# A change to a kernel

A Trainium2 kernel in Tile for eight cores. Each change is traced through the code before it is run; then its result is given, and at the end why.

## The inputs

From the reference program:

~~~python
kernel_name = 'mk_macaron_d1_jaxref_r4_a3cb0b'
~~~

The reference program's inputs, by name, type and shape, before any split over the cores:

~~~text
L0_attn_x: bfloat16 [2, 2048, 256]
L0_attn_Wq: bfloat16 [256, 256]
L0_attn_bq: bfloat16 [256]
L0_attn_Wk: bfloat16 [256, 1024]
L0_attn_bk: bfloat16 [1024]
L0_attn_Wv: bfloat16 [256, 1024]
L0_attn_bv: bfloat16 [1024]
L0_attn_Wo: bfloat16 [1024, 256]
L0_attn_bo: bfloat16 [256]
L0_attn_Wc: bfloat16 [16, 64]
L0_ffn_W_r: bfloat16 [256, 256]
L0_ffn_W_k: bfloat16 [256, 256]
L0_ffn_W_v: bfloat16 [256, 256]
L0_ffn_mu_r: bfloat16 [256]
L0_ffn_mu_k: bfloat16 [256]
~~~

## The kernel

This version passes the check below.

~~~python
import numpy as np
from concourse import bass, mybir
bf16 = mybir.dt.bfloat16
f32 = mybir.dt.float32
AF = mybir.ActivationFunctionType
OP = mybir.AluOpType
ALL = ("core_a", "core_b", "hbm")
G8 = [list(range(8))]
EPS = 1e-5
def input_shard_spec():
    return {
        "L0_attn_x": ("core_a", None, None),
        "L0_attn_Wq": (None, ALL),
        "L0_attn_bq": (ALL,),
        "L0_attn_Wk": (None, ALL),
        "L0_attn_bk": (ALL,),
        "L0_attn_Wv": (None, ALL),
        "L0_attn_bv": (ALL,),
    }
def _select_table():
    t = np.zeros((8, 32, 8), np.float32)
    for c in range(8):
        b, r = divmod(c, 4)
        for i in range(4):
            k = 4 * i + r - 1
            if k >= 0:
                t[c, k, i] = 1.0
                t[c, 8 * (k // 4) + 4 * b + k % 4, 4 + i] = 1.0
    return t
def kernel(tc, ins, outs):
    nc = tc.nc
    x = ins["L0_attn_x"]
    W = {k: ins["L0_ffn_W_" + k] for k in "rkv"}
    table = nc.inline_tensor(_select_table(), name="halo_select")
    from contextlib import ExitStack
    with ExitStack() as es:
        cst = es.enter_context(tc.sbuf_pool(name="cst", bufs=1))
        sm = es.enter_context(tc.sbuf_pool(name="sm", bufs=8))
        wk = es.enter_context(tc.sbuf_pool(name="wk", bufs=4))
        pp = es.enter_context(tc.sbuf_pool(name="pp", bufs=4))
        ps_o = es.enter_context(tc.psum_pool(name="ps_o", bufs=2))
        es_x = es.enter_context(ExitStack())
        ps_x = es_x.enter_context(tc.psum_pool(name="ps_x", bufs=5))
        es.enter_context(tc.manual_schedule(engines={mybir.EngineType.PE}))
        def const(shape, dt, name):
            return cst.tile(shape, dt, name=name)
        wld = {k: const([128, 2, 256], bf16, "wld_" + k) for k in "rkv"}
        xb = const([128, 4, 256], bf16, "xb")
        xh = const([16, 256], bf16, "xh")
        sel32 = const([32, 8], f32, "sel32")
        mu = const([128, 2, 2], bf16, "mu")
        wq = const([128, 2, 32], bf16, "wq")
        wcp = const([128, 128], bf16, "wcp")
        bqp = const([128, 1], bf16, "bqp")
        bk = const([128, 1], bf16, "bk")
        wkk = const([128, 2, 128], bf16, "wkk")
        wv = const([128, 2, 128], bf16, "wv")
        wo = const([128, 8, 256], bf16, "wo")
        bvp = const([128, 128], bf16, "bvp")
        bo = const([128, 256], bf16, "bo")
        xa = [const([128, 8, 256], bf16, f"xa{i}") for i in range(4)]
        yr = [const([128, 8, 128], bf16, f"yr{i}") for i in range(4)]
        og = [const([128, 8, 256], bf16, f"og{i}") for i in range(4)]
        hal = const([32, 256], bf16, "hal")
        qT = [[const([128, 512], bf16, f"qT{b}{i}") for i in range(4)] for b in range(2)]
        kT = [[const([128, 512], bf16, f"kT{b}{i}") for i in range(4)] for b in range(2)]
        V = [[const([128, 4, 2, 65], bf16, f"v{b}{i}") for i in range(4)] for b in range(2)]
        ident = const([128, 128], bf16, "ident")
        mhalf = const([128, 4], f32, "mhalf")
        dummy = const([128, 1], f32, "dummy")
        wz = const([128, 512], bf16, "wz")
        nc.vector.memset(wz[:], 0.0)
        nc.vector.memset(ident[:], 1.0)
        nc.vector.memset(mhalf[:], -0.5)
        nc.scalar.dma_start(out=mu[:, 1, :], in_=ins["L0_ffn_mu_k"].rearrange("(a p) -> p a", p=128))
        nc.scalar.dma_start(out=wld["k"][:], in_=W["k"].rearrange("(a p) c -> p a c", p=128))
        nc.scalar.dma_start(out=xh[:], in_=x[0].rearrange("(k p) f -> k p f", p=128)[:, 127, :])
        pid = nc.sync.partition_id()
        rr = nc.sync.snap(pid % 4) if hasattr(nc.sync, "snap") else pid % 4
        xv = x[0].rearrange("(i q p) f -> q p i f", i=4, q=4, p=128)
        nc.sync.dma_start(out=xb[:, 0, :], in_=xv[bass.ds(rr, 1), :, 0, :].rearrange("o p f -> (o p) f"))
        nc.sync.dma_start(out=sel32[:], in_=table[bass.ds(pid, 1), :, :].rearrange("o p f -> (o p) f"))
        nc.scalar.dma_start(out=mu[:, 0, :], in_=ins["L0_ffn_mu_r"].rearrange("(a p) -> p a", p=128))
        nc.scalar.dma_start(out=wld["r"][:], in_=W["r"].rearrange("(a p) c -> p a c", p=128))
        nc.scalar.dma_start(out=wld["v"][:], in_=W["v"].rearrange("(a p) c -> p a c", p=128))
        nc.sync.dma_start(out=xb[:, 1:4, :], in_=xv[bass.ds(rr, 1), :, 1:4, :].rearrange("o p i f -> (o p) i f"))
        warm_t = ps_x.tile([128, 512], f32, tag="warm", bufs=1, name="warm")
        def warm(n, cols=512, out=None):
            for _ in range(n):
                nc.tensor.matmul((warm_t[:] if out is None else out)[:, 0:cols], lhsT=wz[:, 0:128], rhs=wz[:, 0:cols], start=True, stop=True,
                                 skip_group_check=True)
        warm(8)
        nc.gpsimd.affine_select(out=ident[:], in_=ident[:], pattern=[[-1, 128]], compare_op=OP.is_equal,
                                fill=0.0, base=0, channel_multiplier=1)
        nc.gpsimd.memset(wcp[:], 0.0)
        nc.gpsimd.memset(bqp[:], 0.0)
        for b in range(2):
            for i in range(4):
                nc.gpsimd.memset(V[b][i][:, :, :, 64:65], 1.0)
        nc.scalar.activation(dummy[:], mhalf[:, 0:1], AF.Exp)
        nc.sync.dma_start(out=wkk[:], in_=ins["L0_attn_Wk"].rearrange("(a p) c -> p a c", p=128))
        nc.sync.dma_start(out=wcp[16:32, 0:64], in_=ins["L0_attn_Wc"][:, :])
        nc.sync.dma_start(out=wcp[80:96, 64:128], in_=ins["L0_attn_Wc"][:, :])
        nc.sync.dma_start(out=wq[:], in_=ins["L0_attn_Wq"].rearrange("(a p) c -> p a c", p=128))
        bq_ = ins["L0_attn_bq"].rearrange("(h p o) -> h p o", h=2, o=1)
        nc.sync.dma_start(out=bqp[0:16, :], in_=bq_[0])
        nc.sync.dma_start(out=bqp[64:80, :], in_=bq_[1])
        nc.sync.dma_start(out=bk[:], in_=ins["L0_attn_bk"].rearrange("(p o) -> p o", o=1))
        nc.sync.dma_start(out=wv[:], in_=ins["L0_attn_Wv"].rearrange("(a p) c -> p a c", p=128))
        nc.sync.dma_start(out=bvp[:], in_=ins["L0_attn_bv"][:].partition_broadcast(128))
        nc.sync.dma_start(out=wo[:], in_=ins["L0_attn_Wo"].rearrange("(a p) c -> p a c", p=128))
        nc.sync.dma_start(out=bo[:], in_=ins["L0_attn_bo"][:].partition_broadcast(128))
        cc = es.enter_context(tc.collective(
            replica_groups=G8, sems=16,
            shared_outs=[t[:] for t in xa + yr + og] + [hal[:]]))
        sems = list(cc.sems)
        def bcast(dst, src, **kw):
            s = sems.pop(0)
            inc = cc.remote_dma_broadcast_einops(dst, src, remote_sem=s, **kw)
            cc.wait_inc(s, inc, acquire=[dst])
        x_open = [True]
        early = [True]
        def psum(shape, dt, name):
            if x_open[0]:
                return ps_x.tile(shape, dt, tag="x", name=name)
            return ps_o.tile(shape, dt, tag="o", name=name)
        def copy_out(dst, src):
            if early[0]:
                nc.scalar.copy(dst, src)
            else:
                nc.vector.tensor_copy(dst, src)
        def ln_stats(src, n):
            st = sm.tile([n, 6], f32, name="st", tag="st")
            nc.vector.bn_stats(st[:], src)
            mv = sm.tile([n, 2], f32, name="mv", tag="mv")
            nc.vector.bn_aggr(mv[:], st[:])
            ve = sm.tile([n, 1], f32, name="ve", tag="ve")
            nc.vector.tensor_scalar(ve[:], mv[:, 1:2], EPS, None, op0=OP.add)
            rs = sm.tile([n, 1], f32, name="rs", tag="rs")
            if early[0]:
                nc.gpsimd.tensor_tensor(rs[:], ve[:], mhalf[:n, 0:1], op=OP.pow)
            return mv, rs, ve
        def ln_pow(st, n):
            if not early[0]:
                nc.gpsimd.tensor_tensor(st[1][:], st[2][:], mhalf[:n, 0:1], op=OP.pow)
        def ln_apply(src, dst, st):
            nc.vector.tensor_scalar(dst, src, st[0][:, 0:1], st[1][:], op0=OP.subtract, op1=OP.mult)
        def transposed(src):
            pt = psum([128, 2, 128], bf16, "ptx")
            for ct in range(2):
                nc.tensor.transpose(pt[:, ct, :], src[:, ct * 128:(ct + 1) * 128], ident[:])
            return pt
        wT = {}
        def ffn(xt, resid, out, halo=None):
            pk = psum([128, 2, 128], f32, "pk")
            for s in range(2):
                if s == 1 and halo is not None:
                    halo()
                for jt in range(2):
                    for ct in range(2):
                        nc.tensor.matmul(pk[:, jt, :], lhsT=wT["k"][s][:, ct, jt * 128:(jt + 1) * 128],
                                         rhs=xt[:, ct, 1 - s:129 - s], start=(s == 0 and jt == 0 and ct == 0),
                                         stop=(s == 1 and ct == 1), skip_group_check=True)
            rk = wk.tile([128, 2, 128], bf16, name="rk", tag="rk")
            if early[0]:
                nc.scalar.activation(rk[:], pk[:], AF.Relu)
            else:
                nc.vector.tensor_scalar(rk[:], pk[:], 0.0, None, op0=OP.max)
            pr = psum([128, 256], f32, "pr")
            n = 0
            for s in range(2):
                for ct in range(2):
                    nc.tensor.matmul(pr[:], lhsT=xt[:, ct, 1 - s:129 - s], rhs=wT["r"][s][:, ct, :],
                                     start=(n == 0), stop=(n == 3))
                    n += 1
            if early[0]:
                yield 0.8
            k2 = wk.tile([128, 2, 128], bf16, name="k2", tag="k2")
            nc.vector.tensor_tensor(k2[:], rk[:], rk[:], op=OP.mult)
            th = wk.tile([128, 256], f32, name="th", tag="th")
            nc.scalar.activation(th[:], pr[:], AF.Tanh, scale=0.5)
            if not early[0]:
                yield 0.8
            pv = psum([128, 256], f32, "pv")
            for jt in range(2):
                nc.tensor.matmul(pv[:], lhsT=k2[:, jt, :], rhs=wT["v"][:, jt, :], start=(jt == 0), stop=(jt == 1))
            if early[0]:
                yield 0.3
            u = wk.tile([128, 256], f32, name="u", tag="u")
            nc.vector.scalar_tensor_tensor(u[:], th[:], 1.0, pv[:], op0=OP.add, op1=OP.mult)
            nc.vector.tensor_tensor(out, u[:], resid, op=OP.add)
        xnh = const([16, 256], bf16, "xnh")
        xt1 = [const([128, 2, 129], bf16, f"xt1_{i}") for i in range(4)]
        x1 = [const([128, 256], f32, f"x1_{i}") for i in range(4)]
        phs = const([128, 2, 4], bf16, "phs")
        def stage1(i):
            st = ln_stats(xb[:, i, :], 128)
            yield 0
            assert early[0]
            xn = wk.tile([128, 256], bf16, name="xn", tag="xn")
            ln_apply(xb[:, i, :], xn[:], st)
            pt = transposed(xn)
            if early[0]:
                yield 0.1
            copy_out(xt1[i][:, :, 1:129], pt[:])
            nc.gpsimd.tensor_copy(xt1[i][:, :, 0:1], phs[:, :, i:i + 1])
            yield 0
            yield from ffn(xt1[i], xb[:, i, :], x1[i][:])
            st = ln_stats(x1[i][:], 128)
            yield 0
            if not early[0]:
                ln_pow(st, 128)
                yield 0
            xn2 = wk.tile([128, 256], bf16, name="xn2", tag="xn")
            ln_apply(x1[i][:], xn2[:], st)
            pt = transposed(xn2)
            if early[0]:
                yield 0.1
            xs = wk.tile([128, 2, 128], bf16, name="xs", tag="xs")
            copy_out(xs[:], pt[:])
            if not early[0]:
                yield 0
            bcast(xa[i][:], xs[:].rearrange("p a t -> p (a t)"), repeat="R p f -> S p R f")
        sel = const([32, 8], bf16, "sel")
        muf = const([128, 2, 2], f32, "muf")
        omu = const([128, 2, 2], f32, "omu")
        wT["v"] = const([128, 2, 256], bf16, "wvT")
        for k in "kr":
            wT[k] = (const([128, 2, 256], bf16, f"w{k}T1"), const([128, 2, 256], bf16, f"w{k}T2"))
        def weight_t(k):
            pt = ps_x.tile([128, 2, 256], bf16, tag="x", name="pt")
            for ct in range(2):
                for dt_ in range(2):
                    nc.tensor.transpose(pt[:, ct, dt_ * 128:(dt_ + 1) * 128],
                                        wld[k][:, dt_, ct * 128:(ct + 1) * 128], ident[:])
            return pt
        s1 = [stage1(i) for i in range(4)]
        sth = ln_stats(xh[:], 16)
        nc.vector.tensor_copy(muf[:, 1, :], mu[:, 1, :])
        nc.vector.tensor_scalar(omu[:, 1, :], mu[:, 1, :], -1.0, 1.0, op0=OP.mult, op1=OP.add)
        ptk = weight_t("k")
        for s, m_ in ((0, muf), (1, omu)):
            for ct in range(2):
                nc.scalar.activation(wT["k"][s][:, ct, :], ptk[:, ct, :], AF.Copy, scale=m_[:, 1, ct:ct + 1])
        warm(1)
        next(s1[0])
        ln_apply(xh[:], xnh[:], sth)
        nc.vector.tensor_copy(sel[:], sel32[:])
        nc.vector.tensor_copy(muf[:, 0, :], mu[:, 0, :])
        nc.vector.tensor_scalar(omu[:, 0, :], mu[:, 0, :], -1.0, 1.0, op0=OP.mult, op1=OP.add)
        ptr = weight_t("r")
        for ct in range(2):
            nc.scalar.activation(wT["r"][1][:, ct, :], ptr[:, ct, :], AF.Copy, scale=omu[:, 0, ct:ct + 1])
        ph = ps_x.tile([128, 2, 4], f32, tag="x", name="ph")
        for ct in range(2):
            nc.tensor.matmul(ph[:, ct, :], lhsT=xnh[:, ct * 128:(ct + 1) * 128], rhs=sel[0:16, 0:4],
                             start=True, stop=True)
        next(s1[0])
        nc.vector.tensor_copy(phs[:], ph[:])
        ptv = weight_t("v")
        next(s1[0])
        warm(2, 256)
        nc.vector.tensor_tensor(wT["r"][0][:], ptr[:], muf[:, 0, :].unsqueeze(2).to_broadcast([128, 2, 256]), op=OP.mult)
        nc.scalar.mul(wT["v"][:], ptv[:], 0.25)
        next(s1[1])
        next(s1[0])
        next(s1[0])
        next(s1[1])
        next(s1[1])
        wkT = const([128, 2, 128], bf16, "wkT")
        wcT = const([128, 144], bf16, "wcT")
        wko = const([128, 2, 144], bf16, "wko")
        wcomb = const([128, 2, 128], bf16, "wcomb")
        bcomb = const([128, 1], f32, "bcomb")
        bkc = const([128, 1], f32, "bkc")
        x1b = [const([128, 256], f32, f"x1b_{i}") for i in range(4)]
        def prep_q():
            nc.gpsimd.memset(wcT[:, 128:144], 0.0)
            nc.gpsimd.memset(wko[:, :, 128:144], 0.0)
            pq = psum([128, 3, 128], bf16, "pq")
            for ct in range(2):
                nc.tensor.transpose(pq[:, ct, :], wkk[:, ct, :], ident[:])
            nc.tensor.transpose(pq[:, 2, :], wcp[:], ident[:])
            nc.scalar.copy(wkT[:], pq[:, 0:2, :])
            nc.scalar.copy(wcT[:, 0:128], pq[:, 2, :])
            yield
            pw = psum([128, 2, 128], f32, "pw")
            for ct in range(2):
                nc.tensor.matmul(pw[:, ct, :], lhsT=wkT[:, ct, :], rhs=wcT[:, 0:128], start=True, stop=True)
            nc.scalar.copy(wko[:, :, 0:128], pw[:])
            pb = psum([128, 2], f32, "pb")
            for s_ in range(2):
                nc.tensor.matmul(pb[:, s_:s_ + 1], lhsT=wcT[:, 16 * s_:16 * s_ + 128], rhs=bk[:], start=True, stop=True)
            nc.gpsimd.tensor_copy(wcomb[:], wko[:, :, 0:128])
            nc.gpsimd.tensor_copy(wcomb[:].rearrange("p a (h d) -> p a h d", h=2)[:, :, :, 0:16],
                                  wq[:].rearrange("p a (h d) -> p a h d", h=2))
            nc.scalar.activation(bcomb[:], pb[:, 0:1], AF.Identity, bias=bqp[:])
            nc.scalar.copy(bkc[:], pb[:, 1:2])
        for b in range(2):
            for i in range(1, 4):
                nc.gpsimd.memset(kT[b][i][:], 0.0)
        Y = [const([128, 8, 128], bf16, f"Y{i}") for i in range(4)]
        rec = const([128, 2, 8, 4], f32, "rec")
        def project(b, i):
            xv_ = xa[i][:].rearrange("p r (a t) -> p a r t", a=2)
            p_ = psum([128, 512], f32, "pqk")
            for ct in range(2):
                nc.tensor.matmul(p_[:], lhsT=wcomb[:, ct, :], rhs=xv_[:, ct, 4 * b:4 * b + 4, :],
                                 start=(ct == 0), stop=(ct == 1))
            nc.vector.tensor_scalar(qT[b][i][:], p_[:], bcomb[:], None, op0=OP.add)
            if i == 0:
                p_ = psum([128, 512], f32, "pk0")
                for ct in range(2):
                    nc.tensor.matmul(p_[:], lhsT=wko[:, ct, 16:144], rhs=xv_[:, ct, 4 * b:4 * b + 4, :],
                                     start=(ct == 0), stop=(ct == 1))
                nc.scalar.activation(kT[b][i][:], p_[:], AF.Identity, bias=bkc[:])
                yield 1.06
            else:
                for h in range(2):
                    nc.sync.dma_start(out=kT[b][i][64 * h:64 * h + 16, :], in_=qT[b][i][64 * h + 16:64 * h + 32, :])
            p_ = psum([128, 4, 128], f32, "pvv")
            for q in range(4):
                for ct in range(2):
                    nc.tensor.matmul(p_[:, q, :], lhsT=xv_[:, ct, 4 * b + q, :], rhs=wv[:, ct, :],
                                     start=(ct == 0), stop=(ct == 1))
            nc.vector.tensor_tensor(V[b][i][:, :, :, 0:64], p_[:].rearrange("p q (h l) -> p q h l", h=2),
                                    bvp[:].rearrange("p (h l) -> p h l", h=2).unsqueeze(1).to_broadcast([128, 4, 2, 64]),
                                    op=OP.add)
            yield 1.06
        def finalize(i):
            tail = i == 3
            nc.gpsimd.tensor_tensor(x1b[i][:], x1[i][:], bo[:], op=OP.add)
            yield 0
            pt = psum([128, 8, 128], bf16, "pty")
            for kt in range(8):
                nc.tensor.transpose(pt[:, kt, :], yr[i][:, kt, :], ident[:])
            yT = wk.tile([128, 8, 128], bf16, name="yT", tag="yT")
            if tail:
                nc.scalar.copy(yT[:, 0:4, :], pt[:, 0:4, :])
                nc.vector.tensor_copy(yT[:, 4:8, :], pt[:, 4:8, :])
                warm(3, 256, tail_t)
            else:
                nc.vector.tensor_copy(yT[:], pt[:])
            yield 0.55
            po = psum([128, 256], f32, "po")
            for kt in range(8):
                nc.tensor.matmul(po[:], lhsT=yT[:, kt, :], rhs=wo[:, kt, :], start=(kt == 0), stop=(kt == 7))
            x2 = wk.tile([128, 256], f32, name="x2", tag="x2")
            nc.vector.tensor_tensor(x2[:], po[:], x1b[i][:], op=OP.add)
            st = ln_stats(x2[:], 128)
            if tail:
                warm(10, 256, tail_t)
            yield 1.05
            ln_pow(st, 128)
            yield 0
            xn3 = wk.tile([128, 256], bf16, name="xn3", tag="xn3")
            ln_apply(x2[:], xn3[:], st)
            pt = transposed(xn3)
            xt = wk.tile([128, 2, 129], bf16, name="xt3", tag="xt3")
            copy_out(xt[:, :, 1:129], pt[:])
            if tail:
                warm(2, 256, tail_t)
            yield 0.1
            bcast(hal[8 * i:8 * i + 8, :], xn3[127:128, :], repeat="R p f -> S (R p) f")
            yield 0
            yield 0
            def halo():
                ph = psum([128, 2, 1], f32, "ph3")
                n = 8 * (i + 1)
                for ct in range(2):
                    nc.tensor.matmul(ph[:, ct, :], lhsT=hal[0:n, ct * 128:(ct + 1) * 128],
                                     rhs=sel[0:n, 4 + i:5 + i], start=True, stop=True)
                nc.vector.tensor_copy(xt[:, :, 0:1], ph[:])
            ob = wk.tile([128, 256], bf16, name="ob", tag="ob")
            if not tail:
                halo()
                yield 0.05
            yield from ffn(xt, x2[:], ob[:], halo=halo if tail else None)
            yield 0
            bcast(og[i][:], ob[:], repeat="R p f -> S p R f")
            for b in range(2):
                nc.sync.dma_start(out=outs[0][b, 512 * i:512 * i + 512, :].rearrange("(r p) f -> p r f", p=128),
                                  in_=og[i][:, 4 * b:4 * b + 4, :])
        steps = [(b, g, p) for i in range(4) for b in range(2) for g in (2 * i, 2 * i + 1)
                 for p in [g] + list(range(g))]
        S_t, P_t, acc_t = {}, {}, {}
        def qk(t):
            b, g, p = steps[t]
            S = S_t[t] = ps_s.tile([128, 2, 512], f32, tag="S", name="S")
            for kt in range(2):
                d = 128 if (p == g and kt == 1) else 0
                ki, kq = divmod(2 * p + kt, 4)
                for h in range(2):
                    hs = slice(64 * h, 64 * h + 64)
                    nc.tensor.matmul(S[:, h, 256 * kt:256 * kt + 256 - d],
                                     lhsT=kT[b][ki][hs, kq * 128:(kq + 1) * 128],
                                     rhs=qT[b][g // 2][hs, 256 * (g % 2) + d:256 * (g % 2) + 256],
                                     start=True, stop=True)
        def softexp(t):
            b, g, p = steps[t]
            S = S_t.pop(t)
            P = P_t[t] = pp.tile([128, 2, 512], bf16, tag="P", name="P")
            n = 384 if p == g else 512
            nc.scalar.activation(P[:, :, 0:n], S[:, :, 0:n], AF.Exp, scale=0.125)
            if p == g:
                for kt in range(2):
                    nc.gpsimd.affine_select(out=P[:, :, 256 * kt:256 * kt + 128], in_=P[:, :, 256 * kt:256 * kt + 128],
                                            pattern=[[0, 2], [1, 128]], compare_op=OP.is_ge, fill=0.0,
                                            base=0, channel_multiplier=-1)
        units = [(b, g) for i in range(4) for b in range(2) for g in (2 * i, 2 * i + 1)]
        whole = set(units[:4] + units[-1:])
        def av(t):
            b, g, p = steps[t]
            P = P_t.pop(t)
            first, last = p == g, p == (g - 1 if g else 0)
            full = (b, g) in whole
            if first:
                z0 = units.index((b, g)) % 2
                acc_t[(b, g)] = [ps_a.tile([128, 2, 2, 65], f32, tag=f"acc{z}", name=f"acc{z}")
                                 for z in ([z0] if full else [0, 1])]
            acc = acc_t[(b, g)]
            for kt in range(2):
                ki, kq = divmod(2 * p + kt, 4)
                for h in range(2):
                    for qb in range(2):
                        if first and kt == 1 and qb == 0:
                            continue
                        col = 256 * kt + 128 * qb - (128 if first and kt == 1 else 0)
                        for z in range(len(acc)):
                            zs = slice(0, 128) if full else slice(64 * z, 64 * z + 64)
                            nc.tensor.matmul(acc[z][:, h, qb, :], lhsT=P[zs, h, col:col + 128],
                                             rhs=V[b][ki][zs, kq, h, :],
                                             start=(first and kt == 0 and h == 0 and qb == 0),
                                             stop=(last and kt == 1), skip_group_check=True)
            if last:
                if full:
                    u = acc[0]
                else:
                    lo = wk.tile([128, 2, 2, 65], f32, name="lo", tag="lo")
                    nc.vector.tensor_copy(lo[:], acc[0][:])
                    u = wk.tile([128, 2, 2, 65], f32, name="su", tag="su")
                    nc.vector.tensor_tensor(u[:], lo[:], acc[1][:], op=OP.add)
                rc = rec[:, b, g, :].rearrange("p (h q) -> p h q", h=2)
                nc.vector.reciprocal(rc, u[:, :, :, 64])
                i = g // 2
                s0 = 4 * b + 2 * (g % 2)
                nc.vector.tensor_tensor(
                    Y[i][:, s0:s0 + 2, :].rearrange("p q (h l) -> p h q l", h=2), u[:, :, :, 0:64],
                    rc.unsqueeze(3).to_broadcast([128, 2, 2, 64]), op=OP.mult)
        def hop(task):
            for c in task:
                return c
            return None
        def drain(task):
            for _ in task:
                pass
        pq_ = prep_q()
        hop(s1[0])
        hop(s1[1])
        hop(s1[2])
        hop(pq_)
        hop(s1[0])
        drain(pq_)
        warm(2, 256)
        hop(s1[0])
        hop(s1[1])
        hop(s1[1])
        hop(s1[2])
        hop(s1[2])
        warm(3, 256)
        proj = {(b, i): project(b, i) for i in range(4) for b in range(2)}
        hop(proj[(0, 0)])
        hop(s1[1])
        hop(s1[1])
        es_x.close()
        x_open[0] = False
        ps_s = es.enter_context(tc.psum_pool(name="ps_s", bufs=2))
        ps_a = es.enter_context(tc.psum_pool(name="ps_a", bufs=1))
        qk(0)
        hop(proj[(0, 0)])
        hop(s1[3])
        hop(proj[(1, 0)])
        hop(s1[3])
        early[0] = False
        active = [proj[(1, 0)], s1[2]]
        waiting = [s1[3], proj[(0, 1)], proj[(1, 1)], proj[(0, 2)], proj[(1, 2)], proj[(0, 3)], proj[(1, 3)]]
        start_at = {}
        sends = {}
        credit = 0.0
        turn = 0
        def run_background(credit):
            nonlocal turn
            done = set()
            while credit > 0:
                while len(active) < 2 and waiting:
                    active.append(waiting.pop(0))
                cand = [a_ for a_ in active if id(a_) not in done]
                if not cand:
                    break
                task = cand[turn % len(cand)]
                c = hop(task)
                if c is None:
                    active.remove(task)
                else:
                    done.add(id(task))
                    credit -= c
                    turn += 1
            return credit
        for t in range(len(steps)):
            b, g, p = steps[t]
            if t + 1 < len(steps):
                b1, g1, p1 = steps[t + 1]
                if p1 == g1 and g1 % 2 == 0:
                    drain(s1[g1 // 2])
                    drain(proj[(b1, g1 // 2)])
                qk(t + 1)
            softexp(t)
            for i in sends.pop(t, ()):
                bcast(yr[i][:], Y[i][:], rearrange="R p S f -> S p R f")
            if t in start_at:
                waiting.append(start_at.pop(t))
            credit = min(credit + (0.45 if p < g else 0.35), 1.5)
            late = t >= 1 and steps[t - 1][2] == steps[t - 1][1]
            if late and credit > 0.4:
                credit = run_background(credit)
            if t >= 1:
                av(t - 1)
                bb, gg, pp_ = steps[t - 1]
                if bb == 1 and gg % 2 == 1 and pp_ == gg - 1 and gg < 7:
                    sends[t + 2] = [gg // 2]
                    start_at[t + 4] = finalize(gg // 2)
            if not late and credit > 0.4:
                credit = run_background(credit)
        av(len(steps) - 1)
        for task in active + waiting:
            drain(task)
        tail_t = ps_s.tile([128, 2, 512], f32, tag="S", name="tail_t")[:, 0, :]
        warm(10, 256, tail_t)
        bcast(yr[3][:], Y[3][:], rearrange="R p S f -> S p R f")
        early_tail = True
        drain(finalize(3))
~~~

## The check

Each version is built for the chip and then run in the instruction-level simulator with its race detector on. The run must end, and the outputs must be finite and agree with the reference within bounds. A version can fail by a data race, a semaphore race, a deadlock, NaN or inf, wrong values, a read of memory that it has not written, or a refusal by the build. The simulator fills memory that was never written with NaN and refuses most reads of bytes that still belong to an earlier tile. Tile gives a tile its slot at its first write; tiles of one tag take their slots in the order in which the code first writes them, while other ready work may be reordered; a deadlock over slots is found when the kernel is built.

## Change 1, to the kernel above

~~~diff
--- before.py
+++ after.py
@@ -265,8 +265,6 @@
         next(s1[1])
         next(s1[0])
         next(s1[0])
-        next(s1[1])
-        next(s1[1])
         wkT = const([128, 2, 128], bf16, "wkT")
         wcT = const([128, 144], bf16, "wcT")
         wko = const([128, 2, 144], bf16, "wko")
@@ -302,6 +300,9 @@
         Y = [const([128, 8, 128], bf16, f"Y{i}") for i in range(4)]
         rec = const([128, 2, 8, 4], f32, "rec")
         def project(b, i):
+            if not x_open[0]:
+                for _ in s1[i]:
+                    pass
             xv_ = xa[i][:].rearrange("p r (a t) -> p a r t", a=2)
             p_ = psum([128, 512], f32, "pqk")
             for ct in range(2):
@@ -455,35 +456,38 @@
             for _ in task:
                 pass
         pq_ = prep_q()
-        hop(s1[0])
-        hop(s1[1])
-        hop(s1[2])
         hop(pq_)
+        hop(s1[1])
+        hop(s1[1])
         hop(s1[0])
         drain(pq_)
-        warm(2, 256)
+        hop(s1[1])
+        hop(s1[2])
         hop(s1[0])
+        hop(s1[0])
+        hop(s1[1])
+        hop(s1[1])
+        warm(6, 256)
+        proj = {(b, i): project(b, i) for i in range(4) for b in range(2)}
+        hop(proj[(0, 0)])
         hop(s1[1])
         hop(s1[1])
         hop(s1[2])
         hop(s1[2])
-        warm(3, 256)
-        proj = {(b, i): project(b, i) for i in range(4) for b in range(2)}
-        hop(proj[(0, 0)])
-        hop(s1[1])
-        hop(s1[1])
+        hop(s1[3])
         es_x.close()
         x_open[0] = False
         ps_s = es.enter_context(tc.psum_pool(name="ps_s", bufs=2))
         ps_a = es.enter_context(tc.psum_pool(name="ps_a", bufs=1))
         qk(0)
+        softexp(0)
         hop(proj[(0, 0)])
-        hop(s1[3])
+        hop(proj[(1, 0)])
         hop(proj[(1, 0)])
         hop(s1[3])
         early[0] = False
-        active = [proj[(1, 0)], s1[2]]
-        waiting = [s1[3], proj[(0, 1)], proj[(1, 1)], proj[(0, 2)], proj[(1, 2)], proj[(0, 3)], proj[(1, 3)]]
+        active = [proj[(0, 1)], s1[2]]
+        waiting = [proj[(1, 1)], s1[3], proj[(0, 2)], proj[(1, 2)], proj[(0, 3)], proj[(1, 3)]]
         start_at = {}
         sends = {}
         credit = 0.0
@@ -514,7 +518,8 @@
                     drain(s1[g1 // 2])
                     drain(proj[(b1, g1 // 2)])
                 qk(t + 1)
-            softexp(t)
+            if t:
+                softexp(t)
             for i in sends.pop(t, ()):
                 bcast(yr[i][:], Y[i][:], rearrange="R p S f -> S p R f")
             if t in start_at:
~~~

### Trace

1. The hunks in order.
 - H1 drops two `next(s1[1])` before `wkT`.
 - H2 adds to `project` the line `if not x_open[0]: for _ in s1[i]: pass`.
 - H3 reorders the hops of `s1[0..3]`, `pq_` and `proj` before `es_x.close()`. It touches PSUM tag "x" (5 slots), `xa[0]`, `xa[1]` and two of the 16 semaphores. `warm(2)` and `warm(3)` give way to `warm(6, 256)`.
 - H4 puts `softexp(0)` right after `qk(0)`, runs `proj[(1, 0)]` twice there, and moves the first hop of `s1[3]` ahead of the close. It touches tags "S", "P" and "o".
 - H5 alters the initial `active` and `waiting` lists.
 - H6 guards the loop's `softexp(t)` with `if t:`.

2. Stops of `stage1` while `early[0]` is true: (1) stats, (2) first transpose, (3) copy to `xt1`, (4) `pr`, (5) `pv`, (6) second stats, (7) second transpose. The eighth resume copies `xs`, broadcasts and ends. With `early[0]` false, the stops at 2, 4, 5 and 7 disappear and others take their place.

3. Hops by hand. Before H3, `s1[0]` has had 3+2 = 5 and `s1[1]` one. In H3, `s1[1]` goes to 2 and 3, `s1[0]` to 6, `s1[1]` to 4, `s1[2]` to 1, `s1[0]` to 7 and 8 (sent), and `s1[1]` to 5 and 6. Then come the first stop of `proj[(0, 0)]`, `s1[1]` to 7 and 8 (sent), `s1[2]` to 2 and 3, and `s1[3]` to 1. After the close `s1[3]` goes to 2. When `early[0] = False` runs, `s1[2]` is at 3 and `s1[3]` at 2, just as in the kernel before.

4. Does `assert early[0]` fire? It runs on the second resume. For `s1[2]` that is before the close, and for `s1[3]` it is the last hop before `early[0] = False`. Neither fires.
 Is `rs` written for each early `ln_stats`? First stats are all taken early, so the Pool `pow` is emitted. The second stats of `s1[2]` and `s1[3]` are taken late, and `ln_pow` follows in the same mode. No flip falls between the pair.

5. Does `proj[(0, 0)]` read `xa[0]` before it is acquired? Its hop follows the eighth resume of `s1[0]`, which runs `bcast(xa[i][:], ...)` with `cc.wait_inc(s, inc, acquire=[dst])`. `wcomb`, `wko`, `bcomb` and `bkc` come from `drain(pq_)`, which is earlier still. `xt1[1]` column 0 reads `phs`, written before `prep_q`. All have writers first.

6. PSUM tag "x", 5 slots, PE in program order. After stop 5 of `s1[0]`, `pv` is held until stop 6. `pq` is read inside its own hop by the two `nc.scalar.copy` lines. `pt` of `s1[1]` is held across one hop and then copied. At stop 4 `pr` of `s1[1]` is held until its `th` line. `pw` and `pb` have their readers inside `drain(pq_)`. `pt` of `s1[0]` at stop 7, with `pr` of `s1[1]` still held, makes two. At most three or four live tiles occur, and no held tile's reader needs a later PE result that is blocked by it. No slot cycle.

7. Is an "x" tile left unread when `es_x.close()` runs? `s1[0]` and `s1[1]` are finished; `s1[2]` stands after its `copy_out`; `s1[3]` holds only SBUF statistics; `proj[(0, 0)]` stands after the activation that reads `pk0`. None is open. Banks: before the close 5 + 1 warm + 2 "o" = 8. After it, "S" takes 2 slots of 4 KiB per partition = 4 banks, `acc0` and `acc1` take 2, and "o" 2, again 8. `warm_t` is last used by `warm(6, 256)`, before the close.

8. Tag "o", 2 slots. The order is `pvv` of (0,0), `pqk`, `pk0` and `pvv` of (1,0), then `pt` of `s1[3]`. That `pt` stays unread until `s1[3]` is resumed in the background, now behind `proj[(0, 1)]`, `s1[2]` and `proj[(1, 1)]`. Can this starve the tag? Each intervening user reads its tile before taking the next: `pqk` by `tensor_scalar`, `pvv` by `tensor_tensor`, `pk` by `rk`, `pr` by `th`, `pv` by `u`. One slot suffices for them. The pending copy into `xt1[3]` depends only on its own transposes, so nothing forms a cycle.

9. `softexp(0)`: `steps[0]` = (0,0,0), whose `qk(0)` reads `kT[0][0]` and `qT[0][0]`, both from the first hop of `proj[(0, 0)]`. Written S columns are 0:256 and 256:384, and n = 384, so only written columns are read. The loop at t = 0 runs `qk(1)` in the second "S" slot and skips `softexp`; t = 1 runs it for `P_t[1]`. `S_t.pop(0)` happens once. `av(0)` at t = 1 reads `V[0][0]`, written by the second hop of `proj[(0, 0)]`. "P" has 4 slots.

10. The nested drain in `project`. For `proj[(0, 0)]` `x_open[0]` is true at the start, so it is skipped, and step 5 covers that case. `proj[(1, 0)]` drains `s1[0]`, already exhausted; (0,1) and (1,1) drain `s1[1]`, exhausted. `proj[(0, 2)]` may find `s1[2]` in `active` but not running, since only one background task executes at a time. A generator can therefore be iterated there, and its later `hop` returns None and it is removed. So `xa[2]` and `xa[3]` are always broadcast before they are projected, even with `s1[3]` placed later.

11. Are main-loop reads covered with `proj[(1, 0)]` out of `active`? It has had both hops, so q, k and V of (1,0) are emitted before the loop. At t+1 = 3, (1,0,0), `drain(proj[(1, 0)])` only ends it. At (0,2,2), `drain(proj[(0, 1)])` completes that one whatever its position. `proj[(1, 1)]` is drained at (1,2,2), and similarly up to i = 3.

12. Semaphores: 4 `xa`, 4 `yr`, 4 `hal`, 4 `og` = 16 pops against `sems=16`. The schedule is computed in Python without a core-dependent branch, so every core assigns the same semaphore to the same broadcast, one use each. `finalize` tasks still join `waiting` in order i = 0, 1, 2. Round-robin keeps `hal` rows 0:8(i+1) sent before halo i reads them, since `finalize(i)` joins long after its predecessor and the predecessor advances at the same turn rate.

13. Rotating SBUF tags: the "st", "mv", "ve" and "rs" tiles number 7 before `s1[3]` applies its own, below 8. "xn" tiles are read by transposes in the same hop. The Trainium skill says colliding engine accesses to a bank must be ordered; the moved PSUM reads keep a producer and consumer in the same tile, so that order is a tracked dependency. `softexp(0)` is the same ScalarE read of "S" as in the loop.

14. Weighing: no fault was found. The riskiest new access is a background `project` reading `xa[i]` with `s1[3]` moved later, and `for _ in s1[i]: pass` closes it. The second is the held "o" tile, closed by step 8. The version is forecast to pass.

Verdict before the run: it passes the check (chance of passing: 88 in 100).

### Result

The version passed the check.

## Why change 1 passed

A near version read memory that it had not written, or went out of bounds:

~~~text
concourse.bass_interp.WorkerFailure: Worker process crashed during simulation: 1 (exit code 1), 2 (exit code 1), 3 (exit code 1), 4 (exit code 1), 5 (exit code 1), 6 (exit code 1), 7 (exit code 1), 8 (exit code 1)
Worker 1 raised RuntimeError: Attempt to read data for sbuf tensor xa3_133 (id: 25) accessed memory that's uninitialized
(The other workers' errors are in this exception's `raised`, and on stderr.)
~~~

From that version to this one:

~~~diff
--- before.py
+++ after.py
@@ -301,4 +301,7 @@
         rec = const([128, 2, 8, 4], f32, "rec")
         def project(b, i):
+            if not x_open[0]:
+                for _ in s1[i]:
+                    pass
             xv_ = xa[i][:].rearrange("p r (a t) -> p a r t", a=2)
             p_ = psum([128, 512], f32, "pqk")
~~~

The change moves `s1[3]` behind `proj[(1, 1)]` in `waiting`. The main loop drains `s1[3]` only when it reaches the first step with g1 = 6, while `run_background` may start `proj[(0, 3)]` sooner. From its second stop, `s1[3]` needs six more resumes to reach `bcast(xa[i][:], ...)`; a projection with i of 1 or more has a single `yield` and uses two, its exhausting one included, so the other slot can run ahead.

The added lines `if not x_open[0]:` / `for _ in s1[i]:` prevent this: a projection started after the close finishes its own `stage1` before emitting a read of `xa[i]`.

The near version lacks exactly those lines, and its message names `xa3_133` as uninitialized. Only `project` reads `xa[3]`. A foreground drain takes `s1[3]` first, so the early reader was a background projection for i = 3; the message does not say for which b, likely `proj[(0, 3)]`.

The deciding rule comes from the tools' settled facts: `cc.wait_inc`, as called here, executes nothing itself and makes this core's later accesses of the acquired buffer wait, not its earlier ones. A read emitted before the broadcast gets no wait, so emission order in Python must be right.

The trace in hindsight. The forecast was right. Step 10 decided it, by following the nested drain and the suspended generators, and step 14 named that line as the guard. Recounts agree: five resumes of `s1[0]` before the reordered block, 7 early statistics calls, 16 semaphore pops, 8 banks on both sides of the close, and 384 exponentiated columns.



Step 12's "the predecessor advances at the same turn rate" rests on a guess about `run_background`, not on a traced schedule. Step 8's slot argument was not carried out trip by trip. The pass settles both doubts for this emitted schedule in the build and simulator; a chip run is not run.

To carry over. When generator tasks are requeued so that a producer starts later, compare the producer's remaining resumes with those of the consumers beside it, and check that each consumer drains its producer before emitting its first read; a later `wait_inc` does not protect an earlier read.
